# A change to a kernel

A Trainium2 kernel in raw Bass for eight cores. Each change is traced through the code before it is run; then its result is given, and at the end why.

## The inputs

From the reference program:

~~~python
kernel_name = 'mk_adj_preln_d1_adj_r2_325dd4'
~~~

The reference program's inputs, by name, type and shape, before any split over the cores:

~~~text
x: float32 [128, 120, 512]
adj: float32 [120, 120]
L0_gnn_W1: float32 [512, 128]
L0_gnn_b1: float32 [128]
L0_gnn_W2: float32 [128, 512]
L0_gnn_b2: float32 [512]
L0_gnn_g_w: float32 [128, 120]
L0_gnn_g_b: float32 [128]
L0_gnn_th_w: float32 [128, 120]
L0_gnn_th_b: float32 [128]
L0_gnn_ph_w: float32 [128, 120]
L0_gnn_ph_b: float32 [128]
L0_gnn_wo_w: float32 [120, 128]
L0_gnn_wo_b: float32 [120]
L0_gnn_bn_gamma: float32 [120]
L0_gnn_bn_beta: float32 [120]
L0_gnn_bn_mean: float32 [120]
L0_gnn_bn_var: float32 [120]
~~~

## The kernel

This version passes the check below. Parts that the changes do not touch are left out, as marked.

~~~python
import itertools
from contextlib import ExitStack
import numpy as np
import concourse.bass as bass
from concourse import mybir
from concourse.alu_op_type import AluOpType as ALU
F32, F32R = mybir.dt.float32, mybir.dt.float32r
ACT = mybir.ActivationFunctionType
AX = mybir.AxisListType.X
# ... lines 10 to 15 stand in the diff
STEPS = N - 2
FACTORS = 7
LEAF = 15
LEAF_AT = LEAF + 1
SWEEP_AT = LEAF_AT + 24
SLOTS = 12
SCHEDULE = (("Lk X2", "S", "rS", "A1", "Ln dp", "", "", "c", "cL c2", "Lmax e2", "t3 rE", "dlt"),
            ("", "", "", "", "den", "", "", "rden", "ns", "o", "nf f o2", "thr X1 rc2"))
LATE = ("Lk", "X2")
LATE_FROM = 52
SWEEPS = 48
TRIED_FIRST, TRIED, TRIED_LAST = 10, 16, 8
TRIED_MOST = max(TRIED_FIRST, TRIED, TRIED_LAST)
REFINE, LEAF_REFINE = (1, 3), 2
RUN = 15
RUNS = N // RUN
EPS = 2.0 ** -24
LN_EPS = 1e-5
BN_EPS = 1e-5
def shape_constants():
    p = np.arange(P)[:, None]
    n = np.arange(N)[None, :]
    parts = {
        "ident": p == np.arange(P)[None, :],
        "ones": np.ones((P, P)),
# ... lines 41 to 54 left out
class Chain:
    def __init__(self, engine, sem):
        self.engine, self.sem, self.n = engine, sem, 0
# ... lines 58 to 63 left out
    def link(self, ins):
        self.mark(ins)
        self.wait()
# ... lines 67 to 70 left out
def gnn_block(nc, x, adj, W1, b1, W2, b2, g_w, g_b, th_w, th_b, ph_w, ph_b, wo_w, wo_b,
              bn_gamma, bn_beta, bn_mean, bn_var, consts, out):
    _, at = shape_constants()
    with ExitStack() as ctx:
# ... lines 75 to 78 left out
        def sem(name):
            return ctx.enter_context(nc.semaphore(name))
        bank = [ctx.enter_context(nc.psum_tensor(f"bank{i}", [P, 512], F32)) for i in range(8)]
# ... lines 82 to 84 left out
        ident, ones, above = (const(k) for k in ("ident", "ones", "above"))
        last, index, row_no, frac, spread, tiny = (
            const(k) for k in ("last", "index", "row", "frac", "spread", "tiny"))
        w1_sb = sb("w1_sb", P, DC, HID)
        w2_sb = sb("w2_sb", P, D)
        b2_row = sb("b2_row", 1, D)
        b2_all = sb("b2_all", P, D)
        b1_col = sb("b1_col", P, 1)
        gwb = sb("gwb", P, N1)
        thb = sb("thb", P, N1)
        phb = sb("phb", P, N1)
        wo_sb = sb("wo_sb", P, HID)
        bn = sb("bn", P, 8)
        bnw = sb("bnw", P, 8)
        woS = sb("woS", P, HID)
# ... lines 100 to 102 left out
        id1 = sb("id1", P, N1)
# ... lines 104 to 109 left out
        F = sb("F", P, 3 * (STEPS + 2) + 1)
# ... lines 111 to 152 left out
        bi = sb("bi", P, 32)
# ... lines 154 to 167 left out
        PP = sb("PP", P, RUN + 1, 2 * RUNS)
        rP = sb("rP", P, RUN + 1, 2 * RUNS)
# ... lines 170 to 183 left out
        Y = sb("Y", P, BATCH * HID)
        yb = sb("yb", P, 2, HID)
# ... lines 186 to 194 left out
        w2H = sbr("w2H", P, D)
        w2L = sbr("w2L", P, D)
        fw = sb("fw", P, 3, HID)
        fwH = sbr("fwH", P, 3, HID)
        fwL = sbr("fwL", P, 3, HID)
# ... lines 200 to 217 left out
        s_ls = sem("leaf_sign_ready")
        s_bn = sem("batch_norm_ready")
# ... lines 220 to 235 left out
        s_qg = sem("q_ready")
        s_row = sem("update_rows")
        s_xrow = sem("update_x_rows")
        s_rx = sem("x_rows_copied")
        s_Aq = sem("matrix_half_updated")
        s_A = sem("matrix_updated")
        s_end = sem("first_entry")
        s_T = sem("tridiagonal_row_ready_and_spread")
        s_V = sem("reflectors_ready")
        s_G = sem("reflector_dots")
        s_L = sem("reflector_factor_ready")
        s_pw = sem("power_product")
        s_pc = sem("power_copied")
        s_Q = sem("transform_ready")
        s_lw = sem("leaf_square_ready")
        s_lr = sem("leaf_root_ready")
        s_leaf = sem("leaf_step")
        s_lm = sem("leaf_entry_before_last_ready")
        s_ld = sem("leaf_entries_multiplied")
        s_dp = sem("leaf_mean_ready")
# ... lines 256 to 261 stand in the diff
        s_lp = sem("sweeps_joined_on_dve")
        s_lq = sem("sweeps_joined_on_pe")
        s_tb = sem("leaf_results_turned_and_spread")
        s_lam = sem("largest_eigenvalue_spread")
        s_ind = sem("shifts_compared")
        s_cs = sem("shifts_counted")
        s_xl = [sem("x_loaded_0"), sem("x_loaded_1")]
        s_ysum = sem("row_sum_ready")
        s_ymean = sem("row_mean_ready")
        s_yrelu = sem("relu_ready")
        s_ysq = sem("square_sum_ready")
        s_yrstd = sem("rstd_ready")
        s_ytr = sem("relu_transposed")
        s_yev = sem("relu_transpose_copied")
        s_ymm = sem("first_product")
        s_pool = sem("pool_step")
        s_act = sem("act_step")
        s_fold = sem("folded_weights_ready")
        s_fp = sem("weights_turned_and_copied")
        s_ur = sem("vectors_turned_and_multiplied")
        s_hmm = sem("h_product")
# ... lines 283 to 320 left out
        def _(sp):
            sp.dma_start(A0[0:N, :], adj).then_inc(s_adj, 16)
            sp.dma_start(C[:, :], consts).then_inc(s_adj, 16)
            for i, v in enumerate((bn_gamma, bn_beta, bn_mean, bn_var, wo_b)):
                sp.dma_start(bn[0:N, i:i + 1], column(v, N)).then_inc(s_w, 16)
            sp.dma_start(b1_col[:, :], column(b1, HID)).then_inc(s_w, 16)
            for t, w, b in ((gwb, g_w, g_b), (thb, th_w, th_b), (phb, ph_w, ph_b)):
                sp.dma_start(t[:, 0:N], w).then_inc(s_w, 16)
                sp.dma_start(t[:, N:N1], column(b, HID)).then_inc(s_w, 16)
            sp.dma_start(wo_sb[0:N, :], wo_w).then_inc(s_w, 16)
            sp.dma_start(w1_sb[:, :, :], W1.rearrange("(c p) h -> p c h", p=P)).then_inc(s_w, 16)
            sp.dma_start(w2_sb[:, :], W2).then_inc(s_w, 16)
            sp.dma_start(b2_row[:, :], b2.rearrange("(o d) -> o d", o=1)).then_inc(s_w, 16)
# ... lines 334 to 342 left out
            for b in range(2, BATCH):
# ... lines 344 to 353 left out
            for b in range(2, BATCH):
                store(b - 2, b % 2)
                load_res(b, b % 2, True)
            for par in range(2):
                store(BATCH - 2 + par, par)
            for par in range(2):
                sp.wait_ge(s_st[par], 16 * (BATCH // 2))
        @block.vector
        def _(dve):
# ... lines 363 to 381 left out
            ch.mark(dve.tensor_copy(unit, ident[0:N, 0:N - 1][:, ::-1]))
            ch.mark(dve.tensor_reduce(col[0:N, 0:1], A, AX, ALU.add))
            ch.link(TT(L1[0:N, :], A, ident[0:N, 0:N], ALU.mult))
            ch.link(dve.tensor_reduce(col[0:N, 1:2], L1[0:N, :], AX, ALU.add))
            ch.link(TT(col[0:N, 2:3], col[0:N, 0:1], col[0:N, 1:2], ALU.subtract))
# ... lines 387 to 389 left out
            TS(L2[0:N, :], ident[0:N, 0:N], col[0:N, 7:8], None, ALU.mult).then_inc(s_setv, 1)
            ch.link(STT(out=L1[0:N, :], in0=ident[0:N, 0:N], scalar=col[0:N, 3:4], in1=A,
# ... lines 392 to 397 left out
            ch.link(TT(LQ[0:N, 0:N], bank[1][0:N, 0:N], LQ[0:N, 0:N], ALU.add))
            A1 = LQ[0:N, 0:N]
            ch.link(STT(out=A1, in0=A1, scalar=0.5, in1=ident[0:N, 0:N], op0=ALU.mult, op1=ALU.subtract))
# ... lines 401 to 407 left out
            lo, w, wk, t0, t1 = (bi[:, i:i + 1] for i in range(5))
            lam, half = bi[:, 5:6], bi[:, 6:7]
# ... lines 410 to 415 left out
            def bisect(ch, call, n, a, e, an, counted):
# ... lines 417 to 536 left out
                ch.mark(dve.tensor_reduce(bi[:, 14:16], edge[:, :, :], AX, ALU.max))
# ... lines 538 to 606 left out
                yield
                ch.wait(back=1)
                ch.mark(dve.tensor_reduce(dn, Q, AX, ALU.add))
                yield
                ch.wait(back=1)
                ch.mark(dve.tensor_reduce(up, B, AX, ALU.add))
                yield
                ch.mark(TS(al, a, lam, None, ALU.subtract))
                yield
                ch.wait(back=1)
                ch.mark(dve.reciprocal(ev[:, 4, 0:n - 1], dn[:, 0:n - 1]))
                yield
                ch.mark(dve.reciprocal(ev[:, 3, 1:n], up[:, 1:n]))
                yield
            def runs_begin():
                ch.mark(dve.tensor_copy(NE[:, 0, :], nE2[:, 0:N]))
                ch.mark(dve.tensor_copy(NE[:, 1, 1:N], nE2[:, 1:N][:, ::-1]))
                ch.mark(dve.memset(NE[:, 1, 0:1], 0.0))
                ch.mark(dve.memset(ZZ[:, 0:2, :, :], 0.0))
                ch.mark(dve.memset(RR[:, :, 0:1], 1.0))
# ... lines 627 to 633 stand in the diff
                    return t.rearrange("p g (b i) -> p (g b) i", i=RUN)[:, :, i].unsqueeze(2).broadcast_to([P, 2 * RUNS, 2])
                ch.mark(TT(zs_[:, 0, :, :], ZZ[:, 0, :, :], at_(NE, 0), ALU.mult))
                for i in range(RUN):
                    if i == 0:
                        ch.wait(back=1)
                    else:
                        ch.wait()
                    ch.mark(TT(zt[:, :, :], ZZ[:, i + 1, :, :], at_(DD, i), ALU.mult))
                    if i + 1 < RUN:
                        ch.mark(TT(zs_[:, (i + 1) % 2, :, :], ZZ[:, i + 1, :, :], at_(NE, i + 1), ALU.mult))
                    ch.wait(back=1 if i + 1 < RUN else 0)
                    ch.mark(TT(ZZ[:, i + 2, :, :], zt[:, :, :], zs_[:, i % 2, :, :], ALU.add))
                ch.wait()
                ends = ZZ[:, RUN:RUN + 2, :, :].rearrange("p i (g b) v -> p i g b v", g=2)
                ch.mark(dve.reciprocal(rr[:, :], ends[:, 0, :, 0, 0]))
                ch.wait()
                ch.mark(STT(out=RR[:, :, 1], in0=rr[:, :], scalar=1e30, in1=ends[:, 1, :, 0, 0], op0=ALU.min, op1=ALU.mult))
                ch.wait()
                for b in range(1, RUNS - 1):
                    ch.mark(TT(ry[:, 0, :, :], ends[:, :, :, b, 0], RR[:, :, b].unsqueeze(1).broadcast_to([P, 2, 2]), ALU.mult))
                    ch.wait()
                    ch.mark(TT(ry[:, 1, :, :], ry[:, 0, :, :], ends[:, :, :, b, 1], ALU.add))
                    ch.wait()
                    ch.mark(dve.reciprocal(rr[:, :], ry[:, 1, 0, :]))
                    ch.wait()
                    ch.mark(STT(out=RR[:, :, b + 1], in0=rr[:, :], scalar=1e30, in1=ry[:, 1, 1, :], op0=ALU.min, op1=ALU.mult))
                    ch.wait()
# ... lines 661 to 667 stand in the diff
                def run_view(v):
                    return v.rearrange("p (b i) -> p b i", i=RUN)
                up, dn, ru, rd = (ev[:, i, 0:N] for i in range(1, 5))
                for g, q, r in ((0, dn, rd), (1, up[:, ::-1], ru[:, ::-1])):
                    ch.mark(STT(out=run_view(q), in0=side(rP, g, 0), scalar=1e25, in1=side(PP, g, 1), op0=ALU.min, op1=ALU.mult))
                    ch.mark(STT(out=run_view(r), in0=side(rP, g, 1), scalar=1e25, in1=side(PP, g, 0), op0=ALU.min, op1=ALU.mult))
            def twisted(ch, n, e, an, refine, al, ends_too):
                _, up, dn, ru, rd, z = (ev[:, i, 0:n] for i in range(6))
                ch.wait()
                gam, oh2 = ev[:, 6, 0:n], ev[:, 7, 0:n]
                cum = ev[:, 6, 1:n + 1]
                gs, yt, yb, Pd, Pu = (XB[:, i, 0:n] for i in range(5))
                FD, FU = XB[:, 5, 1:n + 1], XB[:, 6, 0:n]
                if ends_too:
                    ch.mark(dve.reciprocal(rd[:, n - 1:n], dn[:, n - 1:n]))
                    yield
                    ch.mark(dve.reciprocal(ru[:, 0:1], up[:, 0:1]))
                    yield
                ch.mark(TT(gam, dn, up, ALU.add))
                yield
# ... lines 688 to 781 left out
                ch.mark(dve.tensor_tensor_reduce(gs, z, zs[1], 1.0, 0.0, ALU.mult, ALU.add, bi[:, 11:12]))
# ... lines 783 to 787 left out
                ch.mark(TT(t1, t1, bi[:, 11:12], ALU.mult))
                yield
                ch.mark(dve.reciprocal(bi[:, 12:13], t0))
                yield
                ch.wait()
                ch.mark(STT(out=lam, in0=bi[:, 12:13], scalar=t1, in1=lam, op0=ALU.mult, op1=ALU.add))
# ... lines 794 to 901 left out
            def begin_part(k, i):
                if (k, i) >= held[0] and next(begin, None) == "turn":
                    turns.append(k if i < 2 else k + 1)
                    held[0] = turns[-1], SLOTS - 3
# ... lines 906 to 976 left out
            begin, held = leaf_begin(), [(LEAF_AT, SLOTS // 2)]
# ... lines 978 to 1056 left out
            ch.link(TT(TR[0:1, 1:1 + STEPS], TR[0:1, 1:1 + STEPS], xy[0:1, :], ALU.mult))
# ... lines 1058 to 1061 left out
            TT(V[0:N, :], ident[0:N, 1:N - 1][:, ::-1], V[0:N, :], ALU.subtract).then_inc(s_V, 1)
            dve.wait_ge(s_T, 2)
            ch.link(dve.tensor_copy(T[:, :], bank[3][:, 0:2 * N + 1]))
            VV = bank[2][0:STEPS, 0:STEPS]
            dve.wait_ge(s_G, 1)
            ch.link(TT(VL[0:STEPS, :], VV, ident[0:STEPS, 0:STEPS], ALU.mult))
            ch.link(dve.tensor_reduce(dg[0:STEPS, 0:1], VL[0:STEPS, :], AX, ALU.add))
            ch.link(dve.reciprocal(dg[0:STEPS, 1:2], dg[0:STEPS, 0:1]))
            ch.link(TS(dg[0:STEPS, 2:3], dg[0:STEPS, 1:2], -2.0, None, ALU.mult))
# ... lines 1071 to 1087 left out
            def leaf_signs():
# ... lines 1089 to 1303 left out
                lc.wait()
                lc.mark(TS(fac, fac, nz, 1.0, ALU.mult, ALU.add))
                yield
                lc.wait()
                dve.tensor_tensor(lf[:, 500:501], sgnS, fac, ALU.mult).then_inc(s_ls, 1)
                yield
            beside = itertools.chain(late_sweeps(), leaf_signs())
            for _ in bisect(ch, 2, N, a, e, an, bank[2][:, 0:1]):
                next(beside, None)
            for _ in beside:
                pass
            runs_begin()
            is_low, is_high, centre, quarter, reach_, step_, middle, move, below_ = (bi[:, i:i + 1] for i in range(14, 23))
            ch.mark(TT(is_high, is_high, is_low, ALU.subtract))
            ch.mark(TS(quarter, w, 0.25, None, ALU.mult))
            ch.mark(STT(out=centre, in0=w, scalar=0.5, in1=lo, op0=ALU.mult, op1=ALU.add))
            ch.wait(back=2)
            ch.mark(TS(is_low, is_high, 0.5, None, ALU.mult))
            ch.wait()
            ch.mark(STT(out=lam, in0=is_low, scalar=w, in1=centre, op0=ALU.mult, op1=ALU.add))
            ch.mark(TT(is_high, is_high, is_high, ALU.mult))
# ... lines 1325 to 1331 stand in the diff
            ch.wait()
            ch.mark(TS(negative, ev[:, 2, 0:N], 0.0, None, ALU.is_lt))
            ch.mark(TT(reach_, reach_, reach_, ALU.mult))
            ch.wait(back=1)
            ch.link(dve.tensor_reduce(below_, negative, AX, ALU.add))
            ch.link(TS(below_, below_, row_no, None, ALU.is_le))
            ch.link(TS(below_, below_, -2.0, 1.0, ALU.mult, ALU.add))
            ch.mark(STT(out=middle, in0=below_, scalar=step_, in1=centre, op0=ALU.mult, op1=ALU.add))
            for _ in twisted(ch, N, e, an, REFINE[0], DD[:, 0, :], False):
                pass
            ch.link(TT(move, lam, middle, ALU.subtract))
# ... lines 1343 to 1349 stand in the diff
            dve.wait_ge(s_setv, 5)
            dve.wait_ge(s_ls, 2)
            in_half = {}
            def done(name, ins):
                ch.mark(ins)
                in_half[name] = ch.n
            def need(*names):
                dve.wait_ge(s_v, max(in_half[name] for name in names))
            ch.wait()
            done("gaps", TS(dAB, dAB, lam, None, ALU.subtract))
            done("masses", dve.tensor_reduce(sgn[:, 0:8], al.rearrange("p (c i) -> p c i", i=LEAF), AX, ALU.add))
            done("ends_A", TT(zAB[:, 0, :], ec[:, 0:7, LEAF - 1], zc[:, 0:7, LEAF - 2], ALU.mult))
            need("gaps")
            done("rgaps", dve.reciprocal(dAB, dAB))
            done("ends_B", TT(zAB[:, 1, :], eN[:, 1:8, 0], zc[:, 1:8, 1], ALU.mult))
            need("masses")
            done("mass", dve.tensor_tensor_scan(sgn[:, 8:16], sgn[:, 0:8], sgn[:, 0:8], 0.0, ALU.add, ALU.bypass))
            done("turned", TT(cz, cz, zc[:, 1:8, 0], ALU.mult))
            need("rgaps", "ends_B")
            done("ends", TT(zAB, zAB, dAB, ALU.mult))
            need("mass")
# ... lines 1371 to 1392 left out
            done("rz", dve.reciprocal(rz, bi[:, 7:8]))
# ... lines 1394 to 1396 left out
            done("thr", TS(thr, bank[7][:, 0:1], bi[:, 7:8], 8.0 * EPS * 0.5 ** 0.5, ALU.mult, ALU.mult))
# ... lines 1398 to 1421 left out
            TS(dgs[0:N, :], ident[0:N, 0:N], t0[0:N], None, ALU.mult).then_inc(s_setv, 1)
            dve.wait_ge(s_ur, 4)
            STT(out=uiT[0:N, :], in0=bank[2][0:N, 0:N], scalar=t0[0:N], in1=ident[0:N, 0:N], op0=ALU.mult,
# ... lines 1425 to 1428 left out
            ch.mark(dve.tensor_copy(fw[0:N1, 2, 0:N], bank[5][0:N1, 0:N]))
            ch.mark(dve.tensor_copy(woU[:, :], bank[5][:, 128:128 + N]))
            ch.wait(back=1)
            ch.mark(upper(fwH[0:N1, 2, 0:N], fw[0:N1, 2, 0:N]))
            ch.wait()
            lower(fwL[0:N1, 2, 0:N], fw[0:N1, 2, 0:N], fwH[0:N1, 2, 0:N]).then_inc(s_fold, 1)
            def keep_out(b, par):
# ... lines 1436 to 1438 left out
                TT(outA[0:N, :], bank[1][0:N, :], b2_all[0:N, :], ALU.add).then_inc(s_o, 1)
# ... lines 1440 to 1442 left out
                upper(outH[0:N1, par, :], outA[0:N1, :]).then_inc(s_oh, 1)
# ... lines 1444 to 1446 left out
            def lower_psi_g(b, par):
                dve.wait_ge(s_ps, b + 1)
                lower(psiL[0:N1, par, :], bank[2][0:N1, 0:HALF], psiH[0:N1, par, :]).then_inc(s_psl, 1)
# ... lines 1450 to 1499 left out
            for b in range(1, BATCH - 1):
                turn(b, b % 2)
            turn(BATCH - 1, 1, more=False)
            sums(BATCH - 1, 1)
            lower_probs(BATCH - 1, 1)
            residual(BATCH - 1, 1)
        @block.scalar
        def _(act):
            RX = bank[6], bank[1]
            def p_term(k):
# ... lines 1510 to 1513 left out
                act.activation(RPS[0:n, k % 2, 0:n], bank[0][0:n, 0:n], ACT.Copy,
                               scale=F[0:n, 3 * k + 3:3 * k + 4]).then_inc(s_rx, 1)
            def x_term(k):
# ... lines 1517 to 1519 left out
                act.activation(RXS[0:n, k % 2, 0:n], RX[k % 2][0:n, 0:n], ACT.Copy,
                               scale=qg[0:n, k:k + 1]).then_inc(s_rx, 1)
# ... lines 1522 to 1524 left out
            def leaf_sign(s):
                act.wait_ge(s_leaf, t3_done[s])
                act.activation(sd, t3, ACT.Sign, bias=tiny[0:1])
            def leaf_root(s):
                act.wait_ge(s_lw, s + 1)
                act.activation(root, dlt, ACT.Sqrt, scale=dlt, bias=e2).then_inc(s_lr, 1)
            def leaf_entries(s):
                act.wait_ge(s_lb, 2 * s + 1)
                act.activation(d_m, dlt, ACT.Identity, scale=2.0, bias=d_l).then_inc(s_lm, 1)
                act.activation(e2s, e2, ACT.Copy, scale=EPS ** -2)
                act.wait_ge(s_lm, s + 1)
                act.activation(dd, d_m, ACT.Abs, scale=d_l).then_inc(s_ld, 1)
            for k in range(STEPS):
                act.wait_ge(s_dx, k + 1)
                act.activation(sq[0:N - 1 - k, k:k + 1], bank[3][0:N - 1 - k, 3:4], ACT.Sqrt,
                               scale=4.0).then_inc(s_sq, 1)
# ... lines 1541 to 1555 left out
            act.activation(VT[0:STEPS, :], bank[6][0:STEPS, 0:N][:, ::-1], ACT.Copy)
            act.activation(WT[0:STEPS, :], bank[6][0:STEPS, 0:N], ACT.Copy).then_inc(s_pc, 1)
            act.wait_ge(s_pw, 2)
            act.activation(PT[0:STEPS, 0, :], bank[2][0:STEPS, 128:128 + STEPS], ACT.Copy).then_inc(s_pc, 1)
            for j in range(FACTORS):
                act.wait_ge(s_pw, j + 3)
                if j < FACTORS - 1:
                    act.activation(WT[0:STEPS, :], bank[6][0:STEPS, 0:N], ACT.Copy)
                    act.activation(PW[0:STEPS, 1 - j % 2, :], bank[2][0:STEPS, 0:STEPS], ACT.Copy)
                    act.activation(PT[0:STEPS, 1 - j % 2, :], bank[2][0:STEPS, 128:128 + STEPS],
                                   ACT.Copy).then_inc(s_pc, 1)
                else:
                    act.activation(WT[0:STEPS, :], bank[6][0:STEPS, 0:N][:, ::-1], ACT.Copy,
                                   scale=dg[0:STEPS, 2:3]).then_inc(s_pc, 1)
            act.wait_ge(s_pw, FACTORS + 3)
            act.activation(QT[0:N, :], bank[5][0:N, 0:N], ACT.Copy).then_inc(s_Q, 1)
# ... lines 1572 to 1575 left out
            def row_sum(b, par):
# ... lines 1577 to 1579 left out
                act.activation(scr[0:N, :], xin[0:N, par, :], ACT.Copy,
                               accum_out=st[0:N, par, 0:1]).then_inc(s_ysum, 1)
            def relu_squares(b, par):
# ... lines 1583 to 1585 left out
                act.activation(rl[0:N, par, :], xin[0:N, par, :], ACT.Relu,
                               bias=st[0:N, par, 1:2]).then_inc(s_yrelu, 1)
                act.wait_ge(s_ysum, b + 1)
                if b >= 2:
                    act.wait_ge(s_pool, b + POOL0 - 1)
                act.activation(scr[0:N, :], xin[0:N, par, :], ACT.Square, bias=st[0:N, par, 1:2],
                               accum_out=st[0:N, par, 2:3]).then_inc(s_ysq, 1)
            def keep_relu_t(b, par):
                act.wait_ge(s_ytr, b + 1)
                if b >= 2:
                    act.wait_ge(s_ymm, b - 1)
                act.activation(rlT[:, par, :, :], bank[7][:, 0:DC * N].rearrange("p (c n) -> p c n", c=DC),
                               ACT.Copy).then_inc(s_yev, 1)
            def keep_first(b, par):
                act.wait_ge(s_ymm, b + 1)
                act.wait_ge(s_yrstd, b + 1)
                act.activation(Y[0:N, b * HID:(b + 1) * HID], bank[1][0:N, 0:HID], ACT.Copy,
                               scale=st[0:N, par, 5:6]).then_inc(s_act, 1)
            def ln_turn(k, par):
                if 0 <= k < BATCH:
                    keep_first(k, par)
                if k + 3 < BATCH:
                    row_sum(k + 3, 1 - par)
                if -2 <= k < BATCH - 2:
# ... lines 1610 to 1627 stand in the diff
            act.activation(Yt[0:N, :], bank[1][0:N, 0:N], ACT.Copy).then_inc(s_ur, 1)
            act.wait_ge(s_ur, 3)
            act.activation(UR[0:N, :], bank[2][0:N, 0:N], ACT.Copy).then_inc(s_ur, 1)
            def stage1(b, par):
                act.wait_ge(s_hmm, b + 1)
                if b >= 2:
                    act.wait_ge(s_omm, b - 1)
                act.activation(hTH[:, par, :], bank[1][:, 0:N], ACT.Relu, bias=b1_col[:, :])
                act.activation(hT[:, par, :], bank[1][:, 0:N], ACT.Relu, bias=b1_col[:, :]).then_inc(s_h, 1)
            def stage1b(b, par):
                act.wait_ge(s_psmm, b + 1)
                if b >= 2:
                    act.wait_ge(s_fmm, b - 1)
                act.activation(psiH[0:N1, par, :], bank[2][0:N1, 0:HALF], ACT.Copy).then_inc(s_ps, 1)
                act.wait_ge(s_gtmm, b + 1)
                if b >= 2:
                    act.wait_ge(s_fin, b - 1)
                act.activation(gTH[:, par, :, :], bank[3][:, 0:2 * N].rearrange("p (m n) -> p m n", m=2),
                               ACT.Copy).then_inc(s_gt, 1)
            def softmax(b, par):
                if b >= 1:
                    act.wait_ge(s_pn, 2 * b)
                    act.wait_ge(s_rs, b)
                for c in range(DC):
                    if c % 2 == 0:
                        act.wait_ge(s_mx, 2 * b + c // 2 + 1)
                    act.activation(pr[:, c, :], bank[4 + c // 2][:, HALF * (c % 2):HALF * (c % 2 + 1)],
                                   ACT.Exp, bias=nmax[:, par, c:c + 1],
                                   accum_out=ssum[:, par, c:c + 1]).then_inc(s_exp, 1)
            def stage2(b, par):
                if b >= 1:
                    act.wait_ge(s_fin, b)
                for m in range(2):
                    act.wait_ge(s_ptmm, 2 * b + m + 1)
                    act.activation(prH[:, m, :], bank[6 + m][:, :], ACT.Copy).then_inc(s_pt, 1)
# ... lines 1663 to 1671 left out
            for b in range(1, BATCH - 1):
                turn(b, b % 2)
            turn(BATCH - 1, 1, more=False)
            stage2(BATCH - 1, 1)
        @block.gpsimd
        def _(pool):
            pool.memset(bi[:, 8:9], -0.5).then_inc(s_pool, 1)
            pool.memset(bi[:, 9:10], -1.0 / D).then_inc(s_pool, 1)
            pool.memset(bi[:, 10:11], D * LN_EPS).then_inc(s_pool, 1)
            pool.memset(bi[:, 13:14], BN_EPS).then_inc(s_pool, 1)
            pool.wait_ge(s_pool, POOL0)
            pool.wait_ge(s_setv, 1)
            pool.tensor_tensor(col[0:N, 7:8], col[0:N, 3:4], bi[0:N, 8:9], ALU.pow).then_inc(s_setup, 1)
# ... lines 1685 to 1717 left out
                elif s < SWEEPS:
                    pool.wait_ge(s_ns, s + 1)
                    pool.wait_ge(s_lb, 2 * s + 1)
                    pool.tensor_tensor(base, base, ns, ALU.subtract).then_inc(s_lb, 1)
            x_factor(0)
            for k in range(STEPS):
                c = slice(k, k + 1)
                m = N - 1 - k
                if k >= 1:
                    update(k - 1)
                pool.wait_ge(s_sb, k + 1)
                pool.wait_ge(s_rv, k + 1)
                pool.tensor_tensor(gam[0:m, c], SB[0:m, c], rv[0:m, c], ALU.mult).then_inc(s_gr, 1)
                pool.wait_ge(s_gr, 2 * k + 1)
                pool.tensor_tensor(gr[0:m, c], gam[0:m, c], rv[0:m, c], ALU.mult).then_inc(s_gr, 1)
                if k >= SWEEP_AT:
                    leaf_entry(k - SWEEP_AT)
            update(STEPS - 1)
            for half_sweep in range(STEPS - SWEEP_AT, 2 * SWEEPS):
                leaf_entry(half_sweep)
            pool.wait_ge(s_w, 16 * WEIGHTS)
            pool.tensor_scalar(w1_sb[:, :, :], w1_sb[:, :, :], float(D) ** 0.5, 1.0, ALU.mult,
                               ALU.mult).then_inc(s_w1, 1)
            def ln(b, par):
                pool.wait_ge(s_ysum, b + 1)
                if b >= 2:
                    pool.wait_ge(s_ysq, b - 1)
                pool.tensor_tensor(st[0:N, par, 1:2], st[0:N, par, 0:1], bi[0:N, 9:10],
                                   ALU.mult).then_inc(s_ymean, 1)
                pool.wait_ge(s_ysq, b + 1)
                pool.tensor_tensor(st[0:N, par, 3:4], st[0:N, par, 2:3], bi[0:N, 10:11],
                                   ALU.add).then_inc(s_pool, 1)
                pool.wait_ge(s_pool, b + POOL0 + 1)
                if b >= 2:
# ... lines 1752 to 1772 stand in the diff
                    pool.wait_ge(s_ptmm, 2 * b)
                for c in range(0, DC, DC // 2):
                    half_ = slice(c, c + DC // 2)
                    pool.tensor_tensor(prn[:, half_, :], pr[:, half_, :],
                                       rsum[:, par, half_].unsqueeze(2).broadcast_to([P, DC // 2, HALF]),
                                       ALU.mult).then_inc(s_pn, 1)
            def fetch(b, par):
                pool.wait_ge(s_act, b + 1)
                if b >= 2:
                    pool.wait_ge(s_hmm, b - 1)
                pool.tensor_copy(yb[0:N, par, :], Y[0:N, b * HID:(b + 1) * HID]).then_inc(s_yb, 1)
            def lower_out(b, par):
                pool.wait_ge(s_oh, b + 1)
                pool.tensor_tensor(outL[0:N1, par, :], outA[0:N1, :], outH[0:N1, par, :].bitcast(F32),
                                   ALU.subtract).then_inc(s_ol, 1)
            fetch(0, 0)
            fetch(1, 1)
            lower_out(0, 0)
            fetch(2, 0)
            lower_out(1, 1)
            normalise(0, 0)
            for b in range(2, BATCH - 2):
# ... lines 1795 to 1797 left out
            fetch(BATCH - 1, 1)
            for b in (BATCH - 2, BATCH - 1):
                lower_out(b, b % 2)
                normalise(b - 1, (b - 1) % 2)
            normalise(BATCH - 1, 1)
        @block.tensor
        def _(pe):
# ... lines 1805 to 1807 left out
            mm(bank[0][0:N, 0:1], A0[0:N, :], ones[0:N, 0:1], start=True, stop=True).then_inc(s_setp, 1)
            pe.wait_ge(s_setv, 2)
            mm(bank[0][0:N, 0:N], ones[0:N, 0:N], L2[0:N, :], start=True, stop=True).then_inc(s_setp, 1)
            pe.wait_ge(s_setv, 3)
            pe.transpose(bank[1][0:N, 0:N], LQ[0:N, 0:N], ident[0:N, 0:N]).then_inc(s_setp, 1)
# ... lines 1813 to 1815 left out
            def count_shifts(call, n, to):
                pe.wait_ge(s_ind, call)
                mm(to[0:n], CC[0:N, 0:n], ones[0:N, 0:1], start=True, stop=True).then_inc(s_cs, 1)
            def spread_leaf():
                pe.wait_ge(s_lt, 2)
                mm(turned[:, 16:16 + 2 * LEAF + 1], ones[0:1, :], LR[0:1, :], start=True, stop=True).then_inc(s_lt, 1)
            def turn_leaf():
                pe.wait_ge(s_setv, 4)
                for i in range(3):
                    l_ = pe.transpose(turned[0:1, 64 + 16 * i:64 + 16 * i + LEAF], lv[0:LEAF, i:i + 1],
                                      ident[0:LEAF, 0:LEAF])
                l_.then_inc(s_tb, 1)
            def rows(k):
# ... lines 1829 to 1832 left out
                mm(bank[0][0:n, 0:n], spread(F[0:n, 3 * k + 4:3 * k + 5], n), ident[0:n, 0:n], start=True,
                   stop=True).then_inc(s_row, 1)
            def x_rows(k):
# ... lines 1836 to 1838 left out
                mm(RX[k % 2][0:n, 0:n], spread(F[0:n, 3 * k + 3:3 * k + 4], n), ident[0:n, 0:n], start=True,
                   stop=True).then_inc(s_xrow, 1)
            for k in range(STEPS):
# ... lines 1842 to 1854 left out
                if k == LEAF_AT - 1:
                    mm(turned[0:1, 0:1], LQ[0:N, N - 1:N], ident[0:N, N - 1:N], start=True, stop=True).then_inc(s_lt, 1)
# ... lines 1857 to 1864 left out
                mm(bank[5][0:m, k:k + 1], spread(cols[0:m, k:k + 1] if k >= 1 else LQ[0:m, m - 1:m], m), ident[0:m, m - 1:m], start=True,
# ... lines 1866 to 1868 left out
            mm(bank[3][0:1, 16:17], LQ[0:N, N - 1:N], ident[0:N, N - 1:N], start=True, stop=True).then_inc(s_end, 1)
            pe.wait_ge(s_T, 1)
            mm(bank[3][:, 0:2 * N + 1], ones[0:1, :], TR[0:1, :], start=True, stop=True).then_inc(s_T, 1)
            pe.wait_ge(s_V, 1)
            pe.transpose(bank[6][0:STEPS, 0:N], V[0:N, :], ident[0:N, 0:N]).then_inc(s_pw, 1)
            mm(bank[2][0:STEPS, 0:STEPS], V[0:N, :], V[0:N, :], start=True, stop=True).then_inc(s_G, 1)
            def reflectors():
                pe.wait_ge(s_L, 1)
                pe.transpose(bank[2][0:STEPS, 128:128 + STEPS], PW[0:STEPS, 0, :],
                             ident[0:STEPS, 0:STEPS]).then_inc(s_pw, 1)
# ... lines 1879 to 1887 left out
                mm(bank[5][0:N, 0:N], ident[0:N, 0:N], ident[0:N, 0:N], start=True, stop=False)
                mm(bank[5][0:N, 0:N], VT[0:STEPS, :], WT[0:STEPS, :], start=False, stop=True).then_inc(s_pw, 1)
            def transposes(b, par):
# ... lines 1891 to 1893 left out
                for c in range(DC):
                    last_ = pe.transpose(bank[7][:, c * N:(c + 1) * N], rl[0:N, par, c * P:(c + 1) * P],
                                         ident[0:N, 0:N])
                last_.then_inc(s_ytr, 1)
            def first_begin(b, par):
                pe.wait_ge(s_yev, b + 1)
                if b >= 1:
                    pe.wait_ge(s_act, b)
                for c in range(DC // 2):
                    mm(bank[1][0:N, 0:HID], rlT[:, par, c, :], w1_sb[:, c, :], start=c == 0, stop=False,
                       skip_group_check=True)
            def first_end(b, par):
                for c in range(DC // 2, DC):
                    last_ = mm(bank[1][0:N, 0:HID], rlT[:, par, c, :], w1_sb[:, c, :], start=False,
                               stop=c == DC - 1, skip_group_check=True)
                last_.then_inc(s_ymm, 1)
            def turn_sweeps():
                pe.wait_ge(s_Q, 1)
                pe.wait_ge(s_rec, 16)
                for i in range(2):
                    pe.transpose(bank[5][0:LEAF, 64 * i:64 * i + SWEEPS], RS[0:SWEEPS, 16 * i:16 * i + LEAF],
                                 ident[0:SWEEPS, 0:SWEEPS])
                pe.wait_ge(s_lp, 1)
                mm(bank[6][0:LEAF, 0:3 * (SWEEPS + 1)], ones[0:1, 0:LEAF],
                   RW[0:1, 1:4, :].rearrange("o g s -> o (g s)"), start=True, stop=True).then_inc(s_lq, 1)
            def join_sweeps():
                for g in range(4):
                    pe.wait_ge(s_lp, g + 2)
                    mm(bank[5][0:LEAF, 128:129], ones[0:LEAF, 0:LEAF],
                       PK[0:LEAF, 5, (g + 1) * SWEEPS // 4:(g + 1) * SWEEPS // 4 + 1], start=True, stop=True).then_inc(s_lq, 1)
                pe.wait_ge(s_lp, 6)
                mm(bank[3][0:1, 0:SWEEPS], ones[0:LEAF, 0:1], PK[0:LEAF, 3, 0:SWEEPS], start=True, stop=True)
                for i, v in enumerate((0, 1, 3)):
                    l_ = pe.transpose(bank[3][0:1, 64 + 16 * i:64 + 16 * i + LEAF], PC[0:LEAF, v:v + 1],
                                      ident[0:LEAF, 0:LEAF])
                l_.then_inc(s_lq, 1)
# ... lines 1930 to 1935 stand in the diff
            transposes(0, 0)
            transposes(1, 1)
            join_sweeps()
            pe.wait_ge(s_w1, 1)
# ... lines 1940 to 1945 stand in the diff
                    first_begin(k + 1, (k + 1) % 2)
# ... lines 1947 to 1957 stand in the diff
            pe.transpose(bank[1][0:N, 0:N], z, ident[0:N, 0:N]).then_inc(s_ur, 1)
            mm(bank[7][:, 0:1], last[0:N, :], lam, start=True, stop=True).then_inc(s_lam, 1)
            pe.wait_ge(s_ur, 2)
            mm(bank[2][0:N, 0:N], Yt[0:N, :], QT[0:N, :], start=True, stop=True).then_inc(s_ur, 1)
            pe.wait_ge(s_setv, 6)
            pe.wait_ge(s_ur, 4)
            mm(bank[1][0:N, 0:N], UR[0:N, :], dgs[0:N, :], start=True, stop=True).then_inc(s_setp, 1)
            pe.wait_ge(s_setv, 7)
            pe.wait_ge(s_fold, 1)
            mm(bank[5][0:N1, 0:N], id1[0:N, :], uiT[0:N, :], start=True, stop=True)
            mm(bank[5][:, 128:128 + N], woS[0:N, :], uiT[0:N, :], start=True, stop=True).then_inc(s_setp, 1)
            pe.wait_ge(s_setv, 8)
            def parts(to, a, b, start=True, stop=True):
                for i, (p, q) in enumerate(((0, 0), (1, 0), (0, 1))):
                    l_ = mm(to, a[p], b[q], start=start and i == 0, stop=stop and i == 2)
                return l_
            def h_of(b, par):
                if b >= 1:
                    pe.wait_ge(s_o, b)
                pe.wait_ge(s_yb, b + 1)
                mm(bank[1][:, 0:N], yb[0:N, par, :], U[0:N, :], start=True, stop=True).then_inc(s_hmm, 1)
            def out_of(b, par):
                pe.wait_ge(s_hl, b + 1)
                parts(bank[1][0:N, :], (hTH[:, par, :], hTL[:, par, :]), (w2H[:, :], w2L[:, :])).then_inc(s_omm, 1)
            def phi_g(b, par):
                pe.wait_ge(s_oh, b + 1)
                if b == 0:
                    pe.wait_ge(s_fold, 2)
# ... lines 1986 to 1988 left out
                oh_, ol_ = outH[0:N1, par, :], outL[0:N1, par, :]
                wh = [fwH[0:N1, i, :] for i in range(2)]
                wl = [fwL[0:N1, i, :] for i in range(2)]
# ... lines 1992 to 1998 left out
            def psi_gt(b, par):
                pe.wait_ge(s_ph, b + 1)
                mm(bank[2][0:N1, 0:HALF], thb[:, :], phP[:, par, :], start=True, stop=True).then_inc(s_psmm, 1)
# ... lines 2002 to 2006 left out
            def scores(b, par):
# ... lines 2008 to 2010 left out
                for c in range(DC):
                    cs_ = slice(c * P, (c + 1) * P)
                    l_ = parts(bank[4 + c // 2][:, HALF * (c % 2):HALF * (c % 2 + 1)],
                               (outH[0:N1, par, cs_], outL[0:N1, par, cs_]),
                               (psiH[0:N1, par, :], psiL[0:N1, par, :]))
                l_.then_inc(s_fmm, 1)
            def turn_probs(b, par):
                if b >= 1:
                    pe.wait_ge(s_ptl, 2 * b)
                for h in range(2):
                    pe.wait_ge(s_pn, 2 * b + h + 1)
                    for m in range(2):
                        for c in range(h * DC // 2, (h + 1) * DC // 2):
                            l_ = pe.transpose(bank[6 + m][:, c * P:(c + 1) * P],
                                              prn[:, c, m * P:(m + 1) * P], ident[:, :])
                        if h == 1:
                            l_.then_inc(s_ptmm, 1)
            def final_a(b, par):
                if b >= 1:
                    pe.wait_ge(s_res, b)
                parts(bank[0][0:N, :], (fwH[0:N1, 2, 0:N], fwL[0:N1, 2, 0:N]),
                      (outH[0:N1, par, :], outL[0:N1, par, :]), stop=False).then_inc(s_fa, 1)
# ... lines 2033 to 2056 left out
            for b in range(1, BATCH - 1):
                turn(b, b % 2)
            turn(BATCH - 1, 1, more=False)
            final_a(BATCH - 1, 1)
            turn_probs(BATCH - 1, 1)
            final_b(BATCH - 1, 1)
# ... lines 2063 to 2065 left out
def kernel(**inputs):
# ... lines 2067 to 2072 left out
    for name in _INS:
# ... lines 2074 to 2076 left out
        shape = (BATCH, N, D) if name == "x" else a.shape
# ... lines 2078 to 2081 left out
    args.append(nc.dram_tensor("out_0_dram", (BATCH, N, D), _mybir.dt.float32, kind="ExternalOutput").ap())
    gnn_block(nc, *args)
    x_all = arrays["in_x_dram"]
    in_maps = [{**arrays, "in_x_dram": _np.ascontiguousarray(x_all[c * BATCH:(c + 1) * BATCH])} for c in range(CORES)]
    r = _run(nc, in_maps, core_ids=list(range(CORES)))
    return _np.concatenate([r.results[c]["out_0_dram"] for c in range(CORES)], axis=0)
~~~

## The check

Each version is built for the chip and then run in the instruction-level simulator with its race detector on. The run must end, and the outputs must be finite and agree with the reference within bounds. A version can fail by a data race, a semaphore race, a deadlock, NaN or inf, wrong values, a read of memory that it has not written, or a refusal by the build. The simulator fills memory that was never written with NaN and refuses most reads of bytes that still belong to an earlier tile.

## Change 1, to the kernel above

~~~diff
--- before.py
+++ after.py
@@ -10,6 +10,7 @@
 P = 128
 N, D, HID, CORES = 120, 512, 128, 8
 BATCH = 128 // CORES
+HELD = BATCH - 3
 N1 = N + 1
 DC = D // P
 HALF = D // 2
@@ -256,6 +257,7 @@
         s_ns = sem("leaf_shift_ready")
         s_lb = sem("leaf_entry_ready")
         s_begin = sem("leaf_begin_step")
+        s_near = sem("last_factorisation_done")
         s_lt = sem("leaf_row_ready_and_spread")
         s_rd = sem("sweeps_done")
         s_rec = sem("sweeps_turned")
@@ -627,7 +629,7 @@
                 ch.wait()
                 ch.mark(dve.memset(ZZ[:, 1, :, 0:1], 1.0))
                 ch.mark(dve.memset(ZZ[:, 0, :, 1:2].rearrange("p (g b) v -> p g b v", g=2)[:, :, 1:RUNS, :], 1.0))
-            def factors(a):
+            def factors(a, held):
                 ch.mark(TS(DD[:, 0, :], a, lam, None, ALU.subtract))
                 ch.mark(TS(DD[:, 1, :], a[:, ::-1], lam, None, ALU.subtract))
                 def at_(t, i):
@@ -661,7 +663,12 @@
                 by_run = RR[:, :, :].rearrange("p g b -> p (g b)").unsqueeze(1).broadcast_to([P, RUN + 1, 2 * RUNS])
                 ch.link(TT(PP[:, :, :], ZZ[:, 1:RUN + 2, :, 0], by_run, ALU.mult))
                 ch.link(STT(out=PP[:, :, :], in0=PP[:, :, :], scalar=0.0, in1=ZZ[:, 1:RUN + 2, :, 1], op0=ALU.add, op1=ALU.add))
-                ch.link(TS(rP[:, :, :], PP[:, :, :], 1e-37, None, ALU.add))
+                guarded = TS(rP[:, :, :], PP[:, :, :], 1e-37, None, ALU.add)
+                if held:
+                    ch.link(guarded)
+                else:
+                    guarded.then_inc(s_near, 1)
+                    dve.wait_ge(s_near, 1)
                 ch.link(dve.reciprocal(rP[:, :, :], rP[:, :, :]))
                 def side(t, g, lo_):
                     return t[:, lo_:lo_ + RUN, g * RUNS:(g + 1) * RUNS].rearrange("p i b -> p b i")
@@ -1325,7 +1332,7 @@
             ch.wait()
             ch.mark(STT(out=reach_, in0=is_high, scalar=1.0, in1=quarter, op0=ALU.add, op1=ALU.mult))
             ch.mark(STT(out=step_, in0=is_high, scalar=-1.0, in1=quarter, op0=ALU.add, op1=ALU.mult))
-            factors(a)
+            factors(a, True)
             dve.wait_ge(s_tb, 2)
             dve.tensor_copy(sgn[0:N, 120:121], bank[3][0:N, 0:1]).then_inc(s_ls, 1)
             negative = rP.rearrange("p i b -> p (i b)")[:, 0:N]
@@ -1343,7 +1350,7 @@
             ch.link(TT(below_, move, move, ALU.mult))
             ch.link(STT(out=move, in0=below_, scalar=reach_, in1=move, op0=ALU.is_le, op1=ALU.mult))
             ch.link(TT(lam, move, middle, ALU.add))
-            factors(a)
+            factors(a, False)
             for _ in twisted(ch, N, e, an, REFINE[1], DD[:, 0, :], False):
                 pass
             TS(half, t0, 0.5, None, ALU.mult).then_inc(s_setv, 1)
@@ -1610,18 +1617,22 @@
                     keep_relu_t(k + 2, par)
                 if k + 3 < BATCH:
                     relu_squares(k + 3, 1 - par)
+            def fold():
+                act.wait_ge(s_fp, 1)
+                act.activation(fw[0:N1, 0:2, :], bank[3][0:N1, 0:2 * HID].rearrange("p (g h) -> p g h", g=2), ACT.Copy)
+                act.activation(fwH[0:N1, 0:2, :], bank[3][0:N1, 0:2 * HID].rearrange("p (g h) -> p g h", g=2), ACT.Copy)
+                act.activation(b2_all[:, :], bank[4][:, :], ACT.Copy)
+                act.activation(w2H[:, :], w2_sb[:, :], ACT.Copy)
+                act.wait_ge(s_bn, 4)
+                act.activation(woS[0:N, :], wo_sb[0:N, :], ACT.Copy, scale=bnw[0:N, 1:2])
+                act.activation(id1[0:N, 0:N], ident[0:N, 0:N], ACT.Copy)
+                act.activation(id1[0:N, N:N1], bnw[0:N, 3:4], ACT.Identity, scale=bnw[0:N, 1:2],
+                               bias=bn[0:N, 1:2]).then_inc(s_fp, 1)
             for k in range(-3, BATCH):
+                if k + 3 == HELD:
+                    fold()
+                    act.wait_ge(s_near, 1)
                 ln_turn(k, k % 2)
-            act.wait_ge(s_fp, 1)
-            act.activation(fw[0:N1, 0:2, :], bank[3][0:N1, 0:2 * HID].rearrange("p (g h) -> p g h", g=2), ACT.Copy)
-            act.activation(fwH[0:N1, 0:2, :], bank[3][0:N1, 0:2 * HID].rearrange("p (g h) -> p g h", g=2), ACT.Copy)
-            act.activation(b2_all[:, :], bank[4][:, :], ACT.Copy)
-            act.activation(w2H[:, :], w2_sb[:, :], ACT.Copy)
-            act.wait_ge(s_bn, 4)
-            act.activation(woS[0:N, :], wo_sb[0:N, :], ACT.Copy, scale=bnw[0:N, 1:2])
-            act.activation(id1[0:N, 0:N], ident[0:N, 0:N], ACT.Copy)
-            act.activation(id1[0:N, N:N1], bnw[0:N, 3:4], ACT.Identity, scale=bnw[0:N, 1:2],
-                           bias=bn[0:N, 1:2]).then_inc(s_fp, 1)
             act.wait_ge(s_setv, 5)
             act.activation(bi[:, 7:8], bi[:, 3:4], ACT.Sqrt).then_inc(s_setup, 1)
             act.wait_ge(s_ur, 1)
@@ -1752,21 +1763,24 @@
                     pool.wait_ge(s_act, b - 1)
                 pool.tensor_tensor(st[0:N, par, 5:6], st[0:N, par, 3:4], bi[0:N, 8:9],
                                    ALU.pow).then_inc(s_yrstd, 1)
+            def fold():
+                gamma, mean, var, bias = (bn[0:N, i:i + 1] for i in (0, 2, 3, 4))
+                pool.tensor_tensor(bnw[0:N, 0:1], var, bi[0:N, 13:14], ALU.add).then_inc(s_bn, 1)
+                pool.tensor_tensor(bnw[0:N, 3:4], bias, mean, ALU.subtract).then_inc(s_bn, 1)
+                pool.wait_ge(s_bn, 1)
+                pool.tensor_tensor(bnw[0:N, 2:3], bnw[0:N, 0:1], bi[0:N, 8:9], ALU.pow).then_inc(s_bn, 1)
+                pool.wait_ge(s_bn, 3)
+                pool.tensor_tensor(bnw[0:N, 1:2], bnw[0:N, 2:3], gamma, ALU.mult).then_inc(s_bn, 1)
+                pool.wait_ge(s_fp, 2)
+                pool.tensor_tensor(w2L[:, :], w2_sb[:, :], w2H[:, :].bitcast(F32), ALU.subtract)
+                pool.tensor_tensor(fwL[0:N1, 0:2, :], fw[0:N1, 0:2, :], fwH[0:N1, 0:2, :].bitcast(F32),
+                                   ALU.subtract).then_inc(s_fold, 1)
             ln(0, 0)
             ln(1, 1)
             for b in range(2, BATCH):
+                if b == HELD:
+                    fold()
                 ln(b, b % 2)
-            gamma, mean, var, bias = (bn[0:N, i:i + 1] for i in (0, 2, 3, 4))
-            pool.tensor_tensor(bnw[0:N, 0:1], var, bi[0:N, 13:14], ALU.add).then_inc(s_bn, 1)
-            pool.tensor_tensor(bnw[0:N, 3:4], bias, mean, ALU.subtract).then_inc(s_bn, 1)
-            pool.wait_ge(s_bn, 1)
-            pool.tensor_tensor(bnw[0:N, 2:3], bnw[0:N, 0:1], bi[0:N, 8:9], ALU.pow).then_inc(s_bn, 1)
-            pool.wait_ge(s_bn, 3)
-            pool.tensor_tensor(bnw[0:N, 1:2], bnw[0:N, 2:3], gamma, ALU.mult).then_inc(s_bn, 1)
-            pool.wait_ge(s_fp, 2)
-            pool.tensor_tensor(w2L[:, :], w2_sb[:, :], w2H[:, :].bitcast(F32), ALU.subtract)
-            pool.tensor_tensor(fwL[0:N1, 0:2, :], fw[0:N1, 0:2, :], fwH[0:N1, 0:2, :].bitcast(F32),
-                               ALU.subtract).then_inc(s_fold, 1)
             def normalise(b, par):
                 pool.wait_ge(s_rs, b + 1)
                 if b >= 1:
@@ -1930,6 +1944,11 @@
             def spread_sign():
                 pe.wait_ge(s_ls, 1)
                 mm(bank[3][0:N, 0:1], ones[0:1, 0:N], lf[0:1, 500:501], start=True, stop=True).then_inc(s_tb, 1)
+            def fold_begin():
+                pe.wait_ge(s_ls, 2)
+                pe.transpose(bank[3][0:N1, 0:HID], gwb[:, :], ident[:, :])
+                pe.transpose(bank[3][0:N1, HID:2 * HID], phb[:, :], ident[:, :])
+                mm(bank[4][:, :], ones[0:1, :], b2_row[0:1, :], start=True, stop=True).then_inc(s_fp, 1)
             reflectors()
             count_shifts(2, N, bank[2][:, 0:1])
             turn_sweeps()
@@ -1940,6 +1959,8 @@
             first_begin(0, 0)
             first_end(0, 0)
             for k in range(BATCH):
+                if k == HELD - 3:
+                    fold_begin()
                 if k + 2 < BATCH:
                     transposes(k + 2, k % 2)
                 if k + 1 < BATCH:
@@ -1947,11 +1968,6 @@
                     first_end(k + 1, (k + 1) % 2)
                 if k == 4:
                     spread_sign()
-            pe.wait_ge(s_ls, 2)
-            pe.wait_ge(s_act, BATCH)
-            pe.transpose(bank[3][0:N1, 0:HID], gwb[:, :], ident[:, :])
-            pe.transpose(bank[3][0:N1, HID:2 * HID], phb[:, :], ident[:, :])
-            mm(bank[4][:, :], ones[0:1, :], b2_row[0:1, :], start=True, stop=True).then_inc(s_fp, 1)
             pe.wait_ge(s_fp, 2)
             z, lam = ev[0:N, 5, 0:N], bi[0:N, 5:6]
             pe.wait_ge(s_setv, 5)
~~~

### Trace

1. Hunks in order.
- Adds `HELD = BATCH - 3`. With `BATCH = 128 // 8 = 16` it is 13.
- Adds semaphore `s_near`.
- `factors(a, held)`: the write of `rP` either links through `ch` or increments `s_near` and waits for 1. SBUF only.
- First call `factors(a, True)`, second call `factors(a, False)`.
- ScalarE: the fold block (reads bank 3 and bank 4, writes `fw`, `fwH`, `b2_all`, `w2H`, `woS`, `id1`; waits `s_fp` 1 and `s_bn` 4, raises `s_fp`) moves before the turn with `k + 3 == HELD`, followed by a wait for `s_near` 1.
- GpSimd: its fold block (`bnw`, `w2L`, `fwL`; raises `s_bn` four times, waits `s_fp` 2, raises `s_fold`) moves before `ln(13)`.
- TensorE: `fold_begin` (banks 3 and 4, `s_ls` 2, `s_fp`) is defined, then called at `k == HELD - 3`, which is 10. The tail block goes, and with it the waits `s_ls` 2 and `s_act` BATCH.

2. `s_near`. The only increment is `guarded.then_inc(s_near, 1)`, in the call with `held` False. VectorE waits at once for 1 before `dve.reciprocal(rP...)`, so the same-engine read after write is ordered. The skipped `ch` count matters only if later code counts on that link. `ch.mark` after it continues from the engine's own `sem.n`, and the chain count is a Python number that rises only with a mark, so increments and numbers stay equal. The earlier chain instruction is the STT on `PP`, linked and waited. This closes.

3. Does VectorE reach the second `factors` without ScalarE being past its fold? VectorE waits `s_tb` 2 after the first call. `spread_sign()` on TensorE at `k == 4` gives an increment of `s_tb` after `s_ls` 1, ahead of `k == 10`. VectorE then raises `s_ls` to 2, which `fold_begin` needs. Nothing in that printed stretch waits for `s_fp` or `s_bn`. The `s_near` wait alone forms no cycle in the printed lines.

4. TensorE up to `k == 10`. At `k = 9` it does `transposes(11, 1)`, then `first_begin(10, 0)`, which waits `s_yev >= 11` and `s_act >= 10`. ScalarE's turns run with k from -3; turn k does `keep_first(k)`, `row_sum(k + 3)`, `keep_relu_t(k + 2)`, `relu_squares(k + 3)`. After turn 9, `keep_first(0..9)` have given `s_act = 10`, and `keep_relu_t(0..11)` give `s_yev = 12`. So TensorE reaches `fold_begin` and raises `s_fp` to 1. Its write of bank 3 follows `s_ls` 2, raised by the VectorE copy out of bank 3.

5. ScalarE at `k = 10`: `k + 3 == 13`, so `fold()` runs before `ln_turn(10, 0)`. It passes `act.wait_ge(s_fp, 1)`, issues four activations, and stops at `act.wait_ge(s_bn, 4)`. All increments of `s_bn` are the four in GpSimd's `fold`. Before this point `row_sum` has run for 0..12 (`s_ysum = 13`) and `relu_squares` for 0..12 (`s_ysq = 13`).

6. Can GpSimd reach its `fold` with ScalarE standing there? Its calls are `ln(0, 0)`, `ln(1, 1)`, `ln(2, 0)` and so on to `ln(12, 0)`, then `fold()` at `b == 13`. The waits of `ln(b)` are `s_ysum >= b + 1`, `s_ysq >= b - 1`, `s_ysq >= b + 1`, `s_pool >= b + POOL0 + 1`, and for `b >= 2` `pool.wait_ge(s_act, b - 1)` before `st[..., 5:6]` is written.
First trips: `ln(0)` and `ln(1)` have no `s_act` wait. `ln(2)` needs `s_act >= 1`, from `keep_first(0)`.
Middle: `ln(7)` needs `s_act >= 6`, from `keep_first(5)`; ScalarE passes it in turn 5.
`ln(11)` needs `s_act >= 10`, from `keep_first(9)` in turn 9. Met.
`ln(12)` needs `s_ysum >= 13` and `s_ysq >= 13`, both met, then `s_act >= 11`.
The eleventh increment is that of `keep_first(10)`, in ScalarE's turn 10, which stands behind ScalarE's `fold`.

7. Is the count of `s_act` really 10 here, or is it raised elsewhere too? The printed increment is in `keep_first`. `fetch(b)` waits `s_act >= b + 1` to read `Y` of batch b, `first_begin(b)` waits `s_act >= b` for bank 1 of batch b - 1, and the removed line waited for exactly `BATCH`. An offset would make these waits pass before their data. The wait in `ln(b)` also matches: `st[par, 5]` was last read as `scale` by `keep_first(b - 2)`, the increment number `b - 1`. So the value is 10.

8. The cycle: GpSimd stands in `ln(12)` at `s_act >= 11`. ScalarE stands in `fold` at `s_bn >= 4`. The increments of `s_bn` follow `ln(12)` on GpSimd, and the eleventh `s_act` follows `fold` on ScalarE. Each queue issues its waits in program order, so neither can get past. TensorE cannot break this either: it raises neither semaphore. It goes on to `first_begin(11)`, needs `s_act >= 11`, and stops as well. In the old order ScalarE ran all its turns first, so the `s_act` wait was met before `s_bn` was asked for.

9. The removed `pe.wait_ge(s_act, BATCH)`. After the loop TensorE now waits `s_fp` 2 and `s_setv` 5, then writes bank 1 with `pe.transpose(bank[1][0:N, 0:N], z, ...)`. `keep_first(15)` reads bank 1 on ScalarE, after the moved fold, so `s_fp` 2 no longer covers it. `first_begin(15)` covers only `s_act` 15. `s_setv` 5 comes from VectorE, which in the printed lines has no wait on that read. This looks like an unordered write against a read in bank 1; the Trainium skill's PSUM page calls two engines on one bank and quadrant at once a collision. The place lies beyond the stop of step 8, so the run never comes to it.

10. Operands. The moved instructions keep their engines and operand memories: GpSimd touches only SBUF, and ScalarE reads banks 3 and 4. `bn`, `wo_sb` and `w2_sb` are loaded under `s_w`; GpSimd waits `s_w` for `16 * WEIGHTS` before `w1_sb`, ahead of its folds. Nothing for the build to refuse.

11. Weighing: the bank 1 hazard is possible only after turn 15. The cycle between `ln(12)` and ScalarE's `fold` is fixed by program order and counts on every schedule, and it is met first. The forecast is that the run stops with ScalarE, GpSimd and TensorE waiting on each other.

Verdict before the run: it deadlocks (chance of passing: 3 in 100).

### Result

The version deadlocked.

~~~text
DeadlockException: Deadlock detected!
simulate(): machine quiescent with 43 timeline(s) still parked — deadlock:
  core 0 I-11384: parked on SemWait { wait: SyncWait { sync_type: semaphore, id: 107, ant_name: Some("batch_norm_ready"), wait_mode: sem_ge_imm, wait_value: Some(4), wait_reg: None }, receive_overhead_ns: 8 }
  core 0 I-114: parked on SemWait { wait: SyncWait { sync_type: semaphore, id: 161, ant_name: Some("relu_ready"), wait_mode: sem_ge_imm, wait_value: Some(14), wait_reg: None }, receive_overhead_ns: 0 }
  core 0 I-14446: parked on SemWait { wait: SyncWait { sync_type: semaphore, id: 168, ant_name: Some("act_step"), wait_mode: sem_ge_imm, wait_value: Some(11), wait_reg: None }, receive_overhead_ns: 35 }
[cut]
~~~

## Trying a fix

Step 8 found this cycle: `batch_norm_ready` at 4 is ScalarE's `s_bn` wait, `act_step` at 11 the `s_act` count that `keep_first(10)` gives. ScalarE's fold must stand after `keep_first(10)` but before `relu_squares(13)`. Step 9's lost `s_act` wait on TensorE must return as well.

~~~diff
--- before.py
+++ after.py
@@ -1612,4 +1612,7 @@
                 if 0 <= k < BATCH:
                     keep_first(k, par)
+                if k + 3 == HELD:
+                    fold()
+                    act.wait_ge(s_near, 1)
                 if k + 3 < BATCH:
                     row_sum(k + 3, 1 - par)
@@ -1630,7 +1633,4 @@
                                bias=bn[0:N, 1:2]).then_inc(s_fp, 1)
             for k in range(-3, BATCH):
-                if k + 3 == HELD:
-                    fold()
-                    act.wait_ge(s_near, 1)
                 ln_turn(k, k % 2)
             act.wait_ge(s_setv, 5)
@@ -1970,4 +1970,5 @@
                     spread_sign()
             pe.wait_ge(s_fp, 2)
+            pe.wait_ge(s_act, BATCH)
             z, lam = ev[0:N, 5, 0:N], bi[0:N, 5:6]
             pe.wait_ge(s_setv, 5)
~~~

`keep_first(10)` raises `s_act` to 11 before ScalarE asks for `s_bn` 4, so `ln(12)` ends and GpSimd's fold can follow. It receives `s_fp` 2 before `ln(13)`, whose mean ScalarE needs only afterwards. The wait for `s_act` 16 orders the last read of bank 1 before the transpose of `z`. The remaining risk is a left-out wait on VectorE ahead of `s_near`, or an ordering that the removed tail used to supply; both look unlikely. Chance of passing: 88 in 100.

The patched version passed the check.

The run confirms that the patched version ends and agrees with the reference; it was not run on a chip. The patch cures the cycle and keeps the moved folds, giving up that ScalarE's fold and the wait for `s_near` precede `keep_first(10)`. "ScalarE's fold must stand after `keep_first(10)`" holds only while GpSimd's four `s_bn` increments follow `ln(12)`; issuing them earlier is another place. The upper limit, `relu_squares(13)`, rests partly on its left-out wait. No run tested the `s_act` hunk alone.

## Why change 1 failed

The deciding rule comes from the code and the message: a wait holds what follows on its engine, and each missing increment stood behind the other engine's wait. Before the change, ScalarE ran all its turns before its fold, so every `s_act` wait of `ln` could be met before `s_bn` was asked for.

The same waits would hang a chip (not run); the Trainium skill's page on debugging hangs lists unsatisfiable semaphore waits as a cause.

The trace in hindsight. The forecast was right, and steps 6 and 8 decided it. The message prints waits for both counts, 11 and 4, but names no engine; `ln(12)` on GpSimd and `first_begin(11)` on TensorE both wait for `s_act` 11, so the engines, like the count of 10, are derived from the code. Step 9's second fault, the missing order between `keep_first(15)` and the transpose into bank 1, lies past the stop, so the failing run neither confirms nor denies it. The patched version does not have it: it adds `pe.wait_ge(s_act, BATCH)` before that transpose. Step 8 did not mention the third parked wait, `relu_ready` 14, which follows from the stopped ScalarE: `relu_squares(13)` stands behind its fold. Step 9 partly rests on left-out VectorE lines for what `s_setv` 5 covers. Step 11 is wrong that this hazard is possible only after turn 15: it lies between `first_end(15)` on TensorE and the end of the read in `keep_first(15)`, which is part of ScalarE's turn 15.

To carry over. When a block that waits on another engine is moved into the middle of a loop on both engines, check for each wait whether its increment on the other engine stands behind something that needs what the first engine does only after that wait, in the same loop trip or a later one.
